# A change to a kernel

A Trainium2 kernel in raw Bass. Each change is traced through the code before it is run; then its result is given, and at the end why.

## The inputs

From the reference program:

~~~python
kernel_name = 'mk_perceiver_d2_seqx_r4_b8f390'
~~~

The reference program's inputs, by name, type and shape:

~~~text
x: float32 [16, 64, 256]
ctx_1024: float32 [16, 1601, 256]
mask_BxS_ik1: int32 [16, 64]
L0_xattn_Wq: float32 [256, 256]
L0_xattn_bq: float32 [256]
L0_xattn_Wk: float32 [256, 256]
L0_xattn_bk: float32 [256]
L0_xattn_Wv: float32 [256, 256]
L0_xattn_bv: float32 [256]
L0_xattn_Wfc: float32 [256, 256]
L0_xattn_bfc: float32 [256]
L0_attn_W_DQ: float32 [128, 16]
L0_attn_W_UQ: float32 [16, 128]
L0_attn_W_DKV: float32 [256, 16]
L0_attn_W_UKV: float32 [32, 256]
L0_attn_W_QR: float32 [64, 16]
L0_attn_W_KR: float32 [64, 16]
L0_attn_W_O: float32 [16, 16]
L0_attn_q_norm_w: float32 [16]
L0_attn_k_norm_w: float32 [16]
L0_ffn_tile_sigs: float32 [8, 32]
L0_ffn_W: float32 [8, 256, 256]
L0_ffn_b: float32 [8, 256]
L1_xattn_Wq: float32 [256, 256]
L1_xattn_bq: float32 [256]
L1_xattn_Wk: float32 [256, 256]
L1_xattn_bk: float32 [256]
L1_xattn_Wv: float32 [256, 256]
L1_xattn_bv: float32 [256]
L1_attn_W_in: float32 [2056, 256]
L1_attn_conv_w: float32 [512, 1, 4]
L1_attn_conv_b: float32 [512]
L1_attn_A_log: float32 [8, 64]
L1_attn_D: float32 [8]
L1_attn_dt_bias: float32 [8]
L1_attn_W_out: float32 [256, 512]
L1_ffn_gate_w: float32 [64, 256]
L1_ffn_gate_bias: float32 [64]
L1_ffn_We_gate: float32 [64, 256, 128]
L1_ffn_We_up: float32 [64, 256, 128]
L1_ffn_We_down: float32 [64, 128, 256]
L1_ffn_Ws_gate: float32 [256, 128]
L1_ffn_Ws_up: float32 [256, 128]
L1_ffn_Ws_down: float32 [128, 256]
~~~

## The kernel

This version passes the check below. Parts that the changes do not touch are left out, as marked.

~~~python
import math
from contextlib import ExitStack
import numpy as np
import concourse.bass as bass
from concourse import mybir
F32 = mybir.dt.float32
I32 = mybir.dt.int32
BF16 = mybir.dt.bfloat16
ALU = mybir.AluOpType
ACT = mybir.ActivationFunctionType
AX = mybir.AxisListType.X
ds = bass.ds
P = 128
B, S, D = 16, 64, 256
T = B * S
NT = T // P
DH = D // P
# ... lines 18 to 23 left out
NTILE = 8
NH, DS = 8, 64
# ... lines 26 to 31 stand in the diff
NEG = -10000000000.0
def bc(ap, axis, n):
    shape = list(ap.shape)
    shape.insert(axis, n)
    return ap.unsqueeze(axis).broadcast_to(shape)
def wait(eng, sem, value):
    if isinstance(value, int) and value <= 0:
        return
    eng.wait_ge(sem, value)
def perceiver(nc, a, out):
    with ExitStack() as ctx:
        def sb(name, shape, dt=F32, own=ctx):
            return own.enter_context(nc.sbuf_tensor(name, shape, dt))
        def sem(name):
            return ctx.enter_context(nc.semaphore(name))
        ps = ctx.enter_context(nc.psum_tensor("ps", [P, 8, 512], F32))
        xt = sb("xt", [P, NT, D])
        xn = sb("xn", [P, NT, D])
        xnT = sb("xnT", [P, DH, T])
        ident = sb("ident", [P, P])
        stats = sb("stats", [P, NT, 6])
        mv = sb("mv", [P, NT, 2])
# ... lines 54 to 61 stand in the diff
        s_stat = sem("ln_var_ready")
        s_rstd = sem("ln_rstd_ready")
# ... lines 64 to 67 left out
        def layer_norm(starts):
            r = ln_done[0]
            ln_done[0] += 1
            with nc.Block(no_gpsimd_drain=True) as block:
                @block.sync
                def _(sp):
                    starts(sp)
                @block.vector
                def _(dve):
# ... lines 77 to 86 left out
                    for j in range(NT):
                        nc.vector.tensor_scalar(xn[:, j, :], xt[:, j, :], mv[:, j, 0:1], rstd[:, j:j + 1],
                                                ALU.subtract, ALU.mult).then_inc(s_xn, 1)
                @block.gpsimd
                def _(pool):
                    pool.wait_ge(s_stat, r + 1)
                    nc.gpsimd.tensor_tensor(rstd[:], vare[:], neghalf[:, 0:NT], ALU.pow).then_inc(s_rstd, 1)
                @block.tensor
                def _(pe):
                    for j in range(NT):
                        pe.wait_ge(s_xn, r * NT + j + 1)
                        wait(pe, s_cp, r * NT + j - 3 if j > 3 else 0)
                        for h in range(DH):
                            mm = pe.transpose(ps[:, j % 4, h * P:(h + 1) * P], xn[:, j, h * P:(h + 1) * P], ident[:])
                        mm.then_inc(s_tr, 1)
                @block.scalar
                def _(act):
                    for j in range(NT):
                        act.wait_ge(s_tr, r * NT + j + 1)
                        nc.scalar.copy(xnT[:, :, j * P:(j + 1) * P],
                                       ps[:, j % 4, 0:D].rearrange("p (h t) -> p h t", h=DH)).then_inc(s_cp, 1)
        class Weights:
            def __init__(self, own, s):
                self.own, self.s, self.loads = own, s, []
            def put(self, name, shape, src, dt=F32):
                t = sb("w_" + name, shape, dt, own=self.own)
                self.loads.append((t[:], src, self.s))
                return t
            def plain(self, name, src, dt=F32):
                return self.put(name, list(a[src].shape), a[src], dt)
            def rows(self, name, src):
                n = a[src].shape[0] // P
                return self.put(name, [P, n, a[src].shape[1]], a[src].rearrange("(h p) e -> p h e", h=n))
# ... lines 120 to 144 left out
        def load_columns(eng, q, u, ctxT, s):
            eng.dma_start(ctxT[:, u, :, :, :].rearrange("p b h k -> p (b h) k"),
                          a["ctx_T"][ds(q * 4, 4), :, :].rearrange("x p k -> p x k")).then_inc(s[u], 16)
        def load_rows(eng, q, u, ctxN, s):
# ... lines 149 to 151 left out
            eng.dma_start(ctxN[0:KR, u, :, KC, :],
                          a["ctx_1024"][ds(q * 2, 2), KC * P:NK, :].rearrange("b p d -> p b d")).then_inc(s[u], 16)
# ... lines 154 to 178 left out
        def cross_attention(l, make_weights, masked):
# ... lines 180 to 225 left out
            def vec_carried(dve, n, banks):
                for e in range(DH):
                    dve.wait_ge(s_q2mm, 4 * r + 2 * n + e + 1)
                    dst = Q2T[:, e, n * 512:(n + 1) * 512]
                    if masked:
                        ins = nc.vector.tensor_tensor(dst, ps[:, banks[e], :], w["maskf"][:, n * 512:(n + 1) * 512], ALU.mult)
                    else:
                        ins = nc.vector.tensor_copy(dst, ps[:, banks[e], :])
# ... lines 234 to 246 left out
                def _(pe):
                    pe.wait_ge(s_w, w["loads"])
                    pe_queries(pe, 0, (0, 1))
                    pe_carried(pe, 0, (4, 5))
                    pe_constants(pe, 0, 2)
                @block.scalar
                def _(act):
                    act.wait_ge(s_w, w["loads"])
                    act_queries(act, 0, (0, 1))
                @block.vector
                def _(dve):
                    dve.wait_ge(s_w, w["loads"])
                    if masked:
                        nc.vector.tensor_copy(w["maskf"], w["maski"][:])
                        nc.vector.tensor_copy(w["maskcf"], w["maskci"][:])
                        dve.drain()
                        nc.vector.tensor_scalar(w["negc"][:], w["maskcf"], -NEG, NEG, ALU.mult, ALU.add)
                        dve.drain()
                    vec_carried(dve, 0, (4, 5))
                    vec_constants(dve, 0, 2)
# ... lines 267 to 278 left out
            with nc.Block(no_gpsimd_drain=True) as block:
# ... lines 280 to 431 left out
                def act_v(act, p, u):
                    if masked:
                        act.wait_ge(s_vmm, p + 1)
                        for e in range(DH):
                            ins = nc.scalar.activation(vT[:, u, e, :], ps[:, 7, D + e * P:D + (e + 1) * P], ACT.Identity,
# ... lines 437 to 490 left out
        def latent_and_ffn():
# ... lines 492 to 590 left out
            def latent_attention():
# ... lines 592 to 720 left out
                with nc.Block(no_gpsimd_drain=True) as block:
                    def spread(pool, j):
                        u = j % 2
                        wait(pool, s_sc, j - 1)
                        for b in range(2):
                            for h in range(2):
                                ins = nc.gpsimd.tensor_tensor(kz[:, u, b, h, :, :], bc(qkT[:, 2 * h + 1, (2 * j + b) * S:(2 * j + b + 1) * S], 1, 8),
# ... lines 728 to 780 left out
                    def _(dve):
                        def soft(j):
# ... lines 783 to 785 left out
                            nc.vector.scalar_tensor_tensor(sm[:, u, :, :], ps[:, 2 * u:2 * u + 2, :].rearrange("p h (x k) -> p (h x) k", k=S),
                                                           float(HD0) ** -0.5, bc(c_causal[:], 1, H0), ALU.mult, ALU.add).then_inc(s_mk, 1)
# ... lines 788 to 790 left out
                            nc.vector.tensor_tensor(sm[:, u, :, :], sm[:, u, :, :], bc(mx[:, u, :], 2, S), ALU.subtract).then_inc(s_sb, 1)
                        def norm(j):
# ... lines 793 to 798 left out
                            nc.vector.tensor_tensor(av[:, u, :, :], o[:, :, 0:HD0], bc(rden[:, u, :], 2, HD0), ALU.mult).then_inc(s_nm, 1)
# ... lines 800 to 805 left out
                    def _(act):
                        for j in range(NT):
                            u = j % 2
                            act.wait_ge(s_sb, j + 1)
                            nc.scalar.activation(sm[:, u, :, :], sm[:, u, :, :], ACT.Exp).then_inc(s_ex, 1)
                            wait(act, s_av, j - 1)
                            for g in range(2):
                                act.wait_ge(s_pt, 2 * j + g + 1)
                                nc.scalar.copy(pT[:, u, 4 * g:4 * g + 4, :],
                                               ps[:, 4 + g, :].rearrange("p (i t) -> p i t", i=4)).then_inc(s_pc, 1)
                st.close()
            def routed_ffn():
# ... lines 818 to 822 left out
                with nc.Block(no_gpsimd_drain=True) as block:
                    def mask(eng, e, h, t):
                        wait(eng, s_mm, t - 1)
                        e.tensor_tensor(xm[:, t % 2, h, :].rearrange("p (b s) -> p b s", s=S), xnT[:, h, :].rearrange("p (b s) -> p b s", s=S),
                                        bc(sel[:, t, :], 1, B), ALU.mult).then_inc(s_m[h], 1)
                    @block.gpsimd
                    def _(pool):
                        for t in range(NTILE):
                            mask(pool, nc.gpsimd, 1, t)
                        for j in range(NT):
                            nc.gpsimd.tensor_tensor(xt[:, j, :], xt[:, j, :], fbias[:], ALU.add).then_inc(s_bias, 1)
# ... lines 834 to 846 left out
                    def _(dve):
                        for t in range(NTILE):
                            mask(dve, nc.vector, 0, t)
                        for j in range(NT):
                            dve.wait_ge(s_mm, NTILE + j)
                            dve.wait_ge(s_bias, j + 1)
                            nc.vector.tensor_tensor(xt[:, j, :], xt[:, j, :], ps[:, j, 0:D], ALU.add)
# ... lines 854 to 860 left out
        def state_space():
# ... lines 862 to 893 left out
            s_cs = sem("ss_conv_gated")
# ... lines 895 to 900 stand in the diff
                def _(pe):
# ... lines 902 to 907 left out
                    for m in range(4 * CI):
# ... lines 909 to 916 left out
                        if m >= 3 * CI:
                            pe.wait_ge(s_ev, 3 * CI)
                            pe.wait_ge(s_cs, CI)
                            for j in (2 * (m - 3 * CI), 2 * (m - 3 * CI) + 1):
# ... lines 921 to 923 left out
                                mm.then_inc(s_xt, 1)
                @block.scalar
                def _(act):
# ... lines 927 to 932 left out
                    for m in range(4 * CI):
# ... lines 934 to 936 left out
                        if m < CI:
                            nc.scalar.copy(xi[:, c, :, 3:S + 3], src.rearrange("p (b s) -> p b s", s=S)).then_inc(s_ev, 1)
                        elif m < 2 * CI:
                            nc.scalar.activation(sz[:, c, :], src, ACT.Silu).then_inc(s_ev, 1)
                        else:
                            nc.scalar.copy((bT if m < 3 * CI else cT)[:, c, :], src).then_inc(s_ev, 1)
                        if 2 * CI <= m < 3 * CI:
                            act.wait_ge(s_cv, c + 1)
# ... lines 945 to 950 stand in the diff
                    dve.wait_ge(s_a, 1)
# ... lines 952 to 989 left out
                    for j in range(NT):
                        dve.wait_ge(s_xt, j + 1)
                        nc.vector.tensor_tensor(xdt[:, j, :].rearrange("p (n d) -> p n d", d=DS),
                                                ps[:, 4 + j % 4, :].rearrange("p (n d) -> p n d", d=DS),
                                                bc(dt[:, j * NH:(j + 1) * NH], 2, DS), ALU.mult).then_inc(s_xd, 1)
# ... lines 995 to 1056 left out
                def _(act):
                    for c in range(CI):
                        for j in range(NT):
                            act.wait_ge(s_sg, c * NT + j + 1)
                            wait(act, s_g, (c - 1) * NT)
                            nc.scalar.activation(dec[:, c % 2, :, j * P:(j + 1) * P].rearrange("p (a l) t -> p a l t", a=2),
                                                 ps[:, seg_banks(c, j):seg_banks(c, j) + 2, 0:3 * P].rearrange("p a (l t) -> p a l t", l=3), ACT.Exp,
                                                 scale=aneg[:, c:c + 1]).then_inc(s_e, 1)
# ... lines 1065 to 1072 left out
                def _(pool):
                    for c in range(CI):
                        factors(pool, nc.gpsimd, c, 1, cT, s_fr, range(LV) if c else range(LV // 2))
                        if c >= 1:
                            pool.wait_ge(s_yd, 2 * c)
                            nc.gpsimd.tensor_tensor(yT[:, c - 1, :], yT[:, c - 1, :], sz[:, c - 1, :], ALU.mult).then_inc(s_yz, 1)
                    pool.wait_ge(s_yd, 2 * CI)
                    nc.gpsimd.tensor_tensor(yT[:, CI - 1, :], yT[:, CI - 1, :], sz[:, CI - 1, :], ALU.mult).then_inc(s_yz, 1)
                    pool.wait_ge(s_yz, CI)
# ... lines 1082 to 1107 left out
                def _(pe):
                    for j in range(NT):
                        for c in range(CI):
                            mm = pe.matmul(ps[:, j, 0:D], yT[:, c, j * P:(j + 1) * P], wout[:, c, :], start=c == 0, stop=c == CI - 1)
                        mm.then_inc(s_o, 1)
                @block.vector
                def _(dve):
                    for j in range(NT):
                        dve.wait_ge(s_o, j + 1)
                        nc.vector.tensor_tensor(xt[:, j, :], xt[:, j, :], ps[:, j, 0:D], ALU.add)
            st.close()
        def experts():
            st = ExitStack()
            own = lambda name, shape, dt=F32: sb("moe_" + name, shape, dt, own=st)
            W = Weights(st, sem("moe_weights_loaded"))
            gw = W.rows("gw", "L1_ffn_gate_wT")
            gb = W.on_all("gb", "L1_ffn_gate_bias")
# ... lines 1125 to 1140 stand in the diff
            hi = own("hi", [P, NT * G, 7])
            lo = own("lo", [P, NT * G, 7])
# ... lines 1143 to 1149 left out
            rep = own("rep", [P, NT, E])
            cwt = own("cwt", [P, NT, E])
            tot = own("tot", [P, NT])
# ... lines 1153 to 1163 stand in the diff
            unit = own("unit", [P, E])
            slot1 = own("slot1", [P, NT, E])
            owner = own("owner", [P, 1])
            etab = own("etab", [1, P], I32)
# ... lines 1168 to 1170 left out
            hs = own("hs", [P, 2, FE])
            hh = own("hh", [P, 2, FE])
            hT = own("hT", [P, 2, FE])
# ... lines 1174 to 1176 left out
            s_gu2, s_si2, s_hh2, s_ht2, s_hc2, s_dn2, s_yc2, s_ya2 = (sem("shared_" + n) for n in (
                "gate_up", "silu", "hidden", "transposed", "copied", "down", "result_copied", "added"))
            s_ge = sem("moe_gate_exp")
            s_ch = sem("moe_chosen")
# ... lines 1181 to 1190 stand in the diff
                    for j in range(NT):
                        for h in range(DH):
                            mm = pe.matmul(ps[:, 0, j * E:(j + 1) * E], xnT[:, h, j * P:(j + 1) * P], gw[:, h, :],
                                           start=h == 0, stop=h == DH - 1)
                    mm.then_inc(s_gp, 1)
                    for j in range(NT + 2):
# ... lines 1197 to 1202 left out
                        if 1 <= j < NT + 1:
                            pe.wait_ge(s_hh2, j)
                            wait(pe, s_hc2, j - 1)
                            pe.transpose(ps[:, 6, 0:P], hh[:, (j - 1) % 2, :], ident[:]).then_inc(s_ht2, 1)
                        if j >= 2:
                            pe.wait_ge(s_hc2, j - 1)
                            wait(pe, s_yc2, j - 2)
                            pe.matmul(ps[:, 7, 0:D], hT[:, j % 2, :], wsd[:], start=True, stop=True).then_inc(s_dn2, 1)
# ... lines 1211 to 1217 left out
                    pe.matmul(ps[0:1, 3, 0:P], owner[:], ident[:], start=True, stop=True).then_inc(s_et, 1)
                @block.scalar
                def _(act):
                    act.wait_ge(s_gp, 1)
                    nc.scalar.activation(sg[:].rearrange("p j e -> p (j e)"), ps[:, 0, :], ACT.Exp, scale=-1.0).then_inc(s_ge, 1)
                    for j in range(NT + 2):
                        if j < NT:
# ... lines 1225 to 1227 left out
                            nc.scalar.activation(hs[:, j % 2, :], ps[:, 4 + j % 2, 0:FE], ACT.Silu).then_inc(s_si2, 1)
                        if 1 <= j < NT + 1:
                            act.wait_ge(s_ht2, j)
                            wait(act, s_dn2, j - 2)
                            nc.scalar.copy(hT[:, (j - 1) % 2, :], ps[:, 6, 0:P]).then_inc(s_hc2, 1)
                        if j >= 2:
                            act.wait_ge(s_dn2, j - 1)
                            wait(act, s_ya2, j - 3)
# ... lines 1236 to 1241 stand in the diff
                            wait(pool, s_ht2, j - 1)
                            nc.gpsimd.tensor_tensor(hh[:, j % 2, :], hs[:, j % 2, :], up[:, j % 2, :], ALU.mult).then_inc(s_hh2, 1)
                        if j >= 1:
                            pool.wait_ge(s_yc2, j)
                            nc.gpsimd.tensor_tensor(xt[:, j - 1, :], xt[:, j - 1, :], ysh[:, (j - 1) % 2, :], ALU.add).then_inc(s_ya2, 1)
                    pool.wait_ge(s_ya2, NT)
                @block.vector
# ... lines 1249 to 1257 stand in the diff
                    nc.vector.tensor_scalar(sg[:], sg[:], 1.0, None, ALU.add)
                    dve.drain()
# ... lines 1260 to 1303 left out
                    nc.vector.tensor_copy(chb[:], rep[:]).then_inc(s_ch, 1)
# ... lines 1305 to 1310 left out
                    nc.vector.reciprocal(tot[:], tot[:])
                    dve.drain()
# ... lines 1313 to 1331 stand in the diff
                    dve.drain()
                    nc.vector.tensor_reduce(tiles[:], cnt, AX, ALU.add)
# ... lines 1334 to 1342 left out
                    nc.vector.tensor_scalar(first[:], first[:], float(P), 1.0, ALU.mult, ALU.add)
                    dve.drain()
                    nc.vector.tensor_scalar(owner[:], owner[:], float(E - 1), None, ALU.min).then_inc(s_ow, 1)
                    nc.vector.tensor_scalar(trip[:], trip[:], 2, None, ALU.arith_shift_right)
# ... lines 1347 to 1385 stand in the diff
                    step(n, n % 4, n // 4, lambda k, n=n: n >= k)
                with eng.Fori(PEEL // 4, fours) as g:
                    for m in range(4):
                        step(g * 4 + m, m, g, lambda k: True)
                for r in range(LAG):
                    step(fours * 4 + r, r % 4, fours + r // 4, lambda k, r=r: k > r)
            def slots(m, k):
# ... lines 1393 to 1519 stand in the diff
                @block.sync
                def _(sp):
                    fours = LEAST + sp.value_load(trip[0:1, 0:1], min_val=0, max_val=MOST - LEAST)
                    for m in range(4):
                        sp.wait_ge(s_ys[m], fours * 16)
                    for j in range(NT):
                        wait(sp, s_ya, j - RING + 1)
                        sp.dma_start(yg[:, j % RING, :], y_rows[P * P + j * 8 * P:P * P + (j + 1) * 8 * P, :].rearrange("(p k) d -> p (k d)", k=8)
                                     ).then_inc(s_yg[j % RING], 16)
                @block.scalar
                def _(act):
                    for j in range(NT):
                        act.wait_ge(s_ya, j + 1)
                        act.dma_start(out.rearrange("(j b) s d -> j (b s) d", b=2)[j], xt[:, j, :]).then_inc(s_out, 16)
                    act.wait_ge(s_out, 16 * NT)
                @block.vector
# ... lines 1536 to 1545 stand in the diff
            def _(sp):
                sp.dma_start(xt[:], a["x"].rearrange("(j b) s d -> (b s) j d", b=2)).then_inc(s_x, 16)
                sp.dma_start(ident[:], a["c_ident"]).then_inc(s_const, 16)
            @block.vector
            def _(dve):
                nc.vector.memset(neghalf[:], -0.5)
            @block.tensor
            def _(pe):
                pe.wait_ge(s_const, 16)
# ... lines 1555 to 1559 left out
def _constants():
# ... lines 1561 to 1573 left out
    for l in range(LV):
# ... lines 1575 to 1577 left out
        seg.append(same & np.where(right, (tr > mid) & (tr <= tc), (tr > tc) & (tr <= mid)))
        lvl.append((tr // (2 * w) == tc // (2 * w)) & (tr % (2 * w) < w) & (tc % (2 * w) >= w))
    lvl.append(tr == tc)
    c["c_segments"] = np.concatenate(seg, 1).astype(f)
    c["c_levels"] = np.concatenate([v[:, :S] for v in lvl], 1).astype(f)
    c["c_lower"] = np.tile((np.arange(G)[None, :] < np.arange(G)[:, None]).astype(f).reshape(1, -1), (P, 1))
    c["c_iota"] = np.tile(np.arange(P, dtype=f), (P, 1))
    c["c_first"] = np.tile(np.arange(P, dtype=f) * P, (P, 1))
    c["c_next"] = c["c_first"] + f(1)
    c["c_col"] = r.astype(f)[:, None].copy()
    c["c_before"] = (r[:, None] < r[None, :]).astype(f)
    tile, row = np.broadcast_to(np.arange(NT), (P, NT)), np.broadcast_to(r[:, None], (P, NT))
    c["c_tok"] = np.stack([tile * P, row, P * P + tile * P * 8, row * 8], 2).reshape(P, 4 * NT).astype(f)
    c["c_past"] = (tile * 8 + 1).astype(f)
    c["c_spare"] = (np.arange(P)[None, :] * P + r[:, None]).astype(f)
    c["c_positions"] = np.ascontiguousarray(table.T)
    return c
def _arrays(inputs):
    t = {k: np.ascontiguousarray(v) for k, v in inputs.items()}
    lay = {}
    def column(v):
        return np.ascontiguousarray(v.reshape(-1, P).T)
    def T_(name, new):
        lay[new] = np.ascontiguousarray(np.swapaxes(t[name], -1, -2))
    for n in ("x", "ctx_1024", "mask_BxS_ik1", "L0_xattn_Wk", "L0_xattn_bfc"):
        lay[n] = t[n]
    for n in ("L0_xattn_bq", "L0_xattn_bk", "L0_xattn_bv"):
        lay[n] = column(t[n])
# ... lines 1606 to 1608 left out
        lay[n] = t[n]
    T_("L0_ffn_tile_sigs", "L0_ffn_sigsT")
    for n in ("L0_attn_W_DQ", "L0_attn_W_DKV", "L0_attn_W_KR"):
        lay[n + "8"] = np.tile(t[n], (1, 8))
    lay["L0_ffn_WT"] = np.ascontiguousarray(np.swapaxes(t["L0_ffn_W"], 1, 2)).reshape(NTILE * D, D)
    for n in ("L1_xattn_bq", "L1_xattn_bk"):
        lay[n] = column(t[n])
# ... lines 1616 to 1623 left out
    lay["L1_attn_conv_b"] = column(t["L1_attn_conv_b"])
    lay["L1_attn_A_log"] = column(t["L1_attn_A_log"].reshape(-1))
    lay["L1_attn_D2"] = np.ascontiguousarray(t["L1_attn_D"].reshape(CI, 2).T)
    lay["L1_attn_dt_bias"] = t["L1_attn_dt_bias"]
    T_("L1_attn_W_out", "L1_attn_W_outT")
    T_("L1_ffn_gate_w", "L1_ffn_gate_wT")
    lay["L1_ffn_gate_bias"] = t["L1_ffn_gate_bias"]
    gate_up = np.concatenate([t["L1_ffn_We_gate"], t["L1_ffn_We_up"]], 2).reshape(E, DH, P, 2 * FE)
    lay["moe_gate_up"] = np.ascontiguousarray(gate_up.swapaxes(1, 2)).reshape(E, P, DH * 2 * FE)
    lay["L1_ffn_We_down"] = t["L1_ffn_We_down"]
    lay["moe_shared_gu"] = np.concatenate([t["L1_ffn_Ws_gate"], t["L1_ffn_Ws_up"]], 1)
    lay["L1_ffn_Ws_down"] = t["L1_ffn_Ws_down"]
    lay["ctx_T"] = np.ascontiguousarray(np.swapaxes(t["ctx_1024"], 1, 2)).reshape(B * DH, P, NK)
    lay.update(_constants())
    return lay
# ... lines 1639 to 1648 left out
~~~

## The check

Each version is built for the chip and then run in the instruction-level simulator with its race detector on. The run must end, and the outputs must be finite and agree with the reference within bounds. A version can fail by a data race, a semaphore race, a deadlock, NaN or inf, wrong values, a read of memory that it has not written, or a refusal by the build. The simulator fills memory that was never written with NaN and refuses most reads of bytes that still belong to an earlier tile.

## Change 1, to the kernel above

~~~diff
--- before.py
+++ after.py
@@ -26,6 +26,7 @@
 CI = NH * DS // P
 LV = 6
 E, FE = 64, 128
+PW = D + 4
 G = 8
 TG = 4
 BIG = 1.0e30
@@ -54,8 +55,12 @@
         vare = sb("vare", [P, NT])
         rstd = sb("rstd", [P, NT])
         neghalf = sb("neghalf", [P, 32])
-        xn_rows = nc.dram_tensor("xn_rows", (T, D), F32).ap()
+        xg_rows = nc.dram_tensor("xg_rows", (P * P, PW), F32).ap()
         y_rows = nc.dram_tensor("y_rows", (P * P + T * 8, D), F32).ap()
+        fill = sb("fill", [P, PW])
+        s_fill = sem("moe_fill_zero")
+        s_slots = sem("moe_slots_cleared")
+        N_CLEAR = P // 8
         s_x = sem("x_loaded")
         s_const = sem("const_loaded")
         s_out = sem("out_stored")
@@ -895,6 +900,12 @@
             s_xt = sem("ss_x_transposed")
             s_xd = sem("ss_x_scaled")
             with nc.Block(no_gpsimd_drain=True) as block:
+                @block.sync
+                def _(sp):
+                    sp.wait_ge(s_fill, 1)
+                    for i in range(N_CLEAR):
+                        sp.dma_start(xg_rows[i * 8 * P:(i + 1) * 8 * P, :].rearrange("(n p) d -> p n d", p=P), bc(fill[:], 1, 8)
+                                     ).then_inc(s_slots, 16)
                 def banks(m):
                     return 2 * (m % 4) if m < 3 * CI else 2 * (m % 2)
                 @block.tensor
@@ -945,6 +956,7 @@
                             nc.scalar.activation(xc[:, c, :], xc[:, c, :], ACT.Silu).then_inc(s_cs, 1)
                 @block.vector
                 def _(dve):
+                    nc.vector.memset(fill[:], 0.0).then_inc(s_fill, 1)
                     nc.vector.memset(xi[:, :, :, 0:3].rearrange("p c b k -> p (c b) k"), 0.0)
                     dve.wait_ge(s_w, n_w)
                     nc.vector.tensor_copy(dcol[64:128, :], dcol2[64:128, :])
@@ -1125,16 +1137,12 @@
             wsgu = W.rows("wsgu", "moe_shared_gu")
             wsd = W.plain("wsd", "L1_ffn_Ws_down")
             c_lt = W.plain("c_lt", "c_lower")
-            c_iota = W.plain("c_iota", "c_iota")
             c_first = W.plain("c_first", "c_first")
-            c_next = W.plain("c_next", "c_next")
             c_col = W.plain("c_col", "c_col")
             c_before = W.plain("c_before", "c_before")
             c_tok = W.plain("c_tok", "c_tok")
-            c_past = W.plain("c_past", "c_past")
             c_spare = W.plain("c_spare", "c_spare")
             s_w, n_w = W.s, 16 * len(W.loads)
-            s_rows = sem("moe_rows_stored")
             layer_norm(lambda sp: issue(sp, W.loads))
             sg = own("sg", [P, NT, E])
             sc = own("sc", [P, NT, E])
@@ -1153,11 +1161,12 @@
             chb = own("chb", [P, NT, E], BF16)
             before = own("before", [P, P], BF16)
             ones = own("ones", [P, P], BF16)
-            tok = own("tok", [P, 2, NT, 8], BF16)
-            tab = own("tab", [P, NT, E, 4], BF16)
-            rest = own("rest", [P, NT, E])
-            allone = own("allone", [P, NT * E])
-            rank = own("rank", [P, NT, E])
+            pay = own("pay", [P, 2, NT, PW])
+            slots8 = own("slots8", [P, NT, 8])
+            slot8 = own("slot8", [P, NT, 8], I32)
+            w8 = own("w8", [P, NT, 8])
+            pick = own("pick", [P, NT, E])
+            ret = own("ret", [P, NT])
             tiles = own("tiles", [P, E])
             through = own("upto", [P, E])
             first = own("first", [P, E])
@@ -1181,10 +1190,8 @@
             s_ct = sem("moe_counted")
             s_ow = sem("moe_owner_ready")
             s_et = sem("moe_owner_turned")
+            s_sl = sem("moe_slots_ready")
             with nc.Block(no_gpsimd_drain=True) as block:
-                @block.sync
-                def _(sp):
-                    sp.dma_start(xn_rows.rearrange("(j p) d -> p j d", p=P), xn[:]).then_inc(s_rows, 16)
                 @block.tensor
                 def _(pe):
                     pe.wait_ge(s_w, n_w)
@@ -1236,6 +1243,9 @@
                             nc.scalar.copy(ysh[:, j % 2, :], ps[:, 7, 0:D]).then_inc(s_yc2, 1)
                 @block.gpsimd
                 def _(pool):
+                    for u in range(2):
+                        nc.gpsimd.tensor_copy(pay[:, u, :, 0:D], xn[:])
+                    nc.gpsimd.memset(pay[:].rearrange("p u j d -> p (u j) d")[:, :, D + 1:PW], 0.0)
                     for j in range(NT + 1):
                         if j < NT:
                             pool.wait_ge(s_si2, j + 1)
@@ -1249,9 +1259,8 @@
                 def _(dve):
                     dve.wait_ge(s_w, n_w)
                     nc.vector.tensor_copy(before[:], c_before[:])
-                    for u in range(2):
-                        nc.vector.tensor_copy(tok[:, u, :, 0:4], c_tok[:].rearrange("p (j x) -> p j x", x=4))
-                    nc.vector.memset(allone[:], 1.0)
+                    home = c_tok[:].rearrange("p (j x) -> p j x", x=4)
+                    nc.vector.tensor_tensor(ret[:], home[:, :, 2], home[:, :, 3], ALU.add)
                     nc.vector.memset(ones[:], 1.0)
                     nc.vector.memset(unit[:], 1.0)
                     dve.wait_ge(s_ge, 1)
@@ -1313,19 +1322,6 @@
                     nc.vector.tensor_scalar(tot[:], tot[:], 2.5, None, ALU.mult)
                     dve.drain()
                     nc.vector.tensor_tensor(cwt[:], cwt[:], bc(tot[:], 2, E), ALU.mult)
-                    nc.vector.tensor_tensor_scan(rank[:].rearrange("p j e -> p (j e)"), allone[:],
-                                                 rep[:].rearrange("p j e -> p (j e)"), 0.0, ALU.mult, ALU.add)
-                    dve.drain()
-                    nc.vector.tensor_tensor(tab[:, :, :, 0], rank[:], bc(c_past[:], 2, E), ALU.subtract)
-                    nc.vector.tensor_copy(tab[:, :, :, 1], cwt[:])
-                    dve.drain()
-                    nc.vector.tensor_tensor(rest[:], cwt[:], tab[:, :, :, 1], ALU.subtract)
-                    dve.drain()
-                    nc.vector.tensor_copy(tab[:, :, :, 2], rest[:])
-                    dve.drain()
-                    nc.vector.tensor_tensor(rest[:], rest[:], tab[:, :, :, 2], ALU.subtract)
-                    dve.drain()
-                    nc.vector.tensor_copy(tab[:, :, :, 3], rest[:])
                     dve.wait_ge(s_ct, 1)
                     cnt = cmp[:].rearrange("p j g h -> p (j g) h")
                     nc.vector.tensor_tensor(cnt, bc(ps[:, 2, 0:E], 2, 8), bc(c_first[:, 0:8], 1, E), ALU.is_gt)
@@ -1347,39 +1343,35 @@
                     nc.vector.tensor_tensor(slot1[:], ps[:, 1, :].rearrange("p (j e) -> p j e", e=E), bc(first[:], 1, NT), ALU.add)
                     dve.drain()
                     nc.vector.tensor_tensor(slot1[:], slot1[:], rep[:], ALU.mult)
+                    dve.drain()
+                    for j in range(NT):
+                        nc.vector.max(slots8[:, j, :], slot1[:, j, :])
                     dve.wait_ge(s_et, 1)
                     nc.vector.tensor_copy(etab[:], ps[0:1, 3, 0:P])
-            oh = own("oh", [P, 2, NT, P], BF16)
-            idx = own("idx", [P, 4], I32)
+                    dve.drain()
+                    nc.vector.tensor_scalar(slot8[:], slots8[:], -1.0, None, ALU.add).then_inc(s_sl, 1)
+            xg = own("xg", [P, 4, PW])
+            xgT = own("xgT", [P, 2, DH, P])
+            wgu = own("wgu", [P, 4, DH, 2, FE])
+            wdn = own("wdn", [P, 4, D])
+            row = own("row", [P, 4], I32)
             held = own("held", [1, 1])
-            xg = own("xg", [P, 4, D])
-            xgT = own("xgT", [P, 2, DH, P])
-            wgu = own("wgu", [P, 4, DH * 2 * FE])
-            wdn = own("wdn", [P, 4, D])
-            rowf = own("rowf", [P, P])
-            wslot = own("wslot", [P, P])
-            row = own("row", [P, 4], I32)
+            s_held = sem("tile_scatter_may_start")
             ysb = own("ysb", [P, 4, D])
-            s_held = sem("tile_gather_may_start")
-            s_oh = sem("tile_onehot")
-            s_ix = sem("tile_index_product")
-            s_ic = sem("tile_index_ready")
-            s_rw = sem("tile_result_rows_ready")
-            s_ga = [sem(f"tile_gathered{m}") for m in range(4)]
+            s_pk = sem("dispatch_return_rows")
+            s_dp = [[sem(f"dispatch_rows_sent{u}_{j}") for j in range(NT)] for u in range(2)]
+            s_xl = [sem(f"tile_rows_loaded{m}") for m in range(4)]
             s_xt = sem("tile_rows_transposed")
             s_xc = sem("tile_rowsT_copied")
             s_wl = [sem(f"tile_expert_loaded{m}") for m in range(4)]
-            s_wd = [sem(f"tile_down_loaded{m}") for m in range(4)]
             s_gu = sem("tile_gate_up")
             s_si = sem("tile_silu")
             s_hh = sem("tile_hidden")
-            s_ht = sem("tile_hidden_transposed")
-            s_hc = sem("tile_hiddenT_copied")
             s_dn = sem("tile_down")
             s_yc = sem("tile_result_copied")
             s_ys = [sem(f"tile_stored{m}") for m in range(4)]
-            PEEL = 12
-            LAG = 9
+            PEEL = 8
+            LAG = 2
             def run(eng, step):
                 fours = LEAST + eng.value_load(trip[0:1, 0:1], min_val=0, max_val=MOST - LEAST)
                 for n in range(PEEL):
@@ -1393,127 +1385,122 @@
                 return (m - k) % 4, (m - k) % 2
             def round_of(g, m, k):
                 return g - (k - m + 3) // 4 if k > m else g
+            def early(k):
+                return isinstance(k, int) and k < 4
             with nc.Block(no_gpsimd_drain=True) as block:
                 @block.tensor
                 def _(pe):
                     def step(n, m, g, live):
-                        if live(5):
-                            k, (a4, a2) = n - 5, slots(m, 5)
-                            pe.wait_ge(s_ga[a4], (round_of(g, m, 5) + 1) * 16)
+                        if live(0):
+                            k, (a4, a2) = n, slots(m, 0)
+                            pe.wait_ge(s_xl[a4], (round_of(g, m, 0) + 1) * 16)
+                            wait(pe, s_xc, k - 1)
                             for h in range(DH):
                                 mm = pe.transpose(ps[:, a2, h * P:(h + 1) * P], xg[:, a4, h * P:(h + 1) * P], ident[:])
                             mm.then_inc(s_xt, 1)
-                        if live(6):
-                            k, (a4, a2) = n - 6, slots(m, 6)
-                            pe.wait_ge(s_xc, k + 1)
-                            pe.wait_ge(s_wl[a4], (round_of(g, m, 6) + 1) * 16)
-                            for h in range(DH):
-                                mm = pe.matmul(ps[:, 2 + a2, 0:2 * FE], xgT[:, a2, h, :], wgu[:, a4, h * 2 * FE:(h + 1) * 2 * FE], start=h == 0, stop=h == DH - 1)
-                            mm.then_inc(s_gu, 1)
-                        if live(8):
-                            k, (a4, a2) = n - 8, slots(m, 8)
-                            pe.wait_ge(s_hc, k + 1)
-                            pe.wait_ge(s_wd[a4], (round_of(g, m, 8) + 1) * 16)
-                            wait(pe, s_yc, k - 1)
-                            pe.matmul(ps[:, 5 + a2, 0:D], hT[:, a2, :], wdn[:, a4, :], start=True, stop=True).then_inc(s_dn, 1)
-                        if live(7):
-                            k, (a4, a2) = n - 7, slots(m, 7)
-                            pe.wait_ge(s_hh, k + 1)
-                            pe.transpose(ps[:, 4, 0:P], hh[:, a2, :], ident[:]).then_inc(s_ht, 1)
                         if live(1):
                             k, (a4, a2) = n - 1, slots(m, 1)
-                            if isinstance(k, int) and k < 2:
-                                pe.wait_ge(s_oh, k + 1)
-                            wait(pe, s_ic, k)
-                            for j in range(NT):
-                                mm = pe.matmul(ps[:, 7, 8 * a4:8 * a4 + 8], oh[:, a2, j, :], tok[:, a2, j, :], start=j == 0, stop=j == NT - 1)
-                            mm.then_inc(s_ix, 1)
+                            pe.wait_ge(s_xc, k + 1)
+                            pe.wait_ge(s_wl[a4], (round_of(g, m, 1) + 1) * 32)
+                            wait(pe, s_hh, k - 1)
+                            for x in range(2):
+                                for h in range(DH):
+                                    mm = pe.matmul(ps[:, 2 + a2, x * P:(x + 1) * P], wgu[:, a4, h, x, :],
+                                                   xgT[:, a2, h, :], start=h == 0, stop=h == DH - 1)
+                            mm.then_inc(s_gu, 1)
+                        if live(2):
+                            k, (a4, a2) = n - 2, slots(m, 2)
+                            pe.wait_ge(s_hh, k + 1)
+                            wait(pe, s_yc, k - 1)
+                            pe.matmul(ps[:, 4 + a2, 0:D], hT[:, a2, :], wdn[:, a4, :], start=True, stop=True
+                                      ).then_inc(s_dn, 1)
                     run(pe, step)
                 @block.vector
                 def _(dve):
+                    for k in range(8):
+                        if k >= 2:
+                            for j in range(NT):
+                                dve.wait_ge(s_dp[k % 2][j], 16 * (k // 2))
+                        nc.vector.tensor_scalar(pay[:, k % 2, :, D], ret[:], float(k), None, ALU.add).then_inc(s_pk, 1)
+                        nc.vector.tensor_tensor(pick[:], slot1[:], bc(slots8[:, :, k], 2, E), ALU.is_equal)
+                        dve.drain()
+                        nc.vector.tensor_tensor(pick[:], pick[:], cwt[:], ALU.mult)
+                        dve.drain()
+                        nc.vector.tensor_reduce(w8[:, :, k], pick[:], AX, ALU.add)
+                        dve.drain()
                     def step(n, m, g, live):
-                        if live(8):
-                            k, (a4, a2) = n - 8, slots(m, 8)
-                            if not (isinstance(k, int) and k < 4):
-                                dve.wait_ge(s_ys[a4], round_of(g, m, 8) * 16)
-                            nc.vector.tensor_tensor(row[:, a4:a4 + 1], rowf[:, ds(k, 1)], c_spare[:, ds(k, 1)], ALU.max).then_inc(s_rw, 1)
-                        if live(2):
-                            k, (a4, a2) = n - 2, slots(m, 2)
-                            dve.wait_ge(s_ix, k + 1)
-                            o = 8 * a4
-                            nc.vector.tensor_reduce(wslot[:, ds(k, 1)], ps[:, 7, o + 5:o + 8], AX, ALU.add)
-                            nc.vector.tensor_reduce(rowf[:, ds(k, 1)], ps[:, 7, o + 2:o + 5], AX, ALU.add)
-                            with nc.allow_low_precision("whole numbers below 1024"):
-                                nc.vector.tensor_reduce(idx[:, a4:a4 + 1], ps[:, 7, o:o + 2], AX, ALU.add).then_inc(s_ic, 1)
                         if live(0):
-                            e = dve.value_load(etab[0:1, ds(n, 1)], min_val=0, max_val=E - 1)
-                            nc.vector.tensor_copy(tok[:, m % 2, :, 4:8].unsqueeze(2), tab[:, :, ds(e, 1), :])
-                            nc.vector.scalar_tensor_tensor(oh[:, m % 2, :, :], slot1[:, :, ds(e, 1)].broadcast_to([P, NT, P]),
-                                                           c_next[:, ds(n, 1)], bc(c_iota[:], 1, NT), ALU.subtract, ALU.is_equal
-                                                           ).then_inc(s_oh, 1)
-                        if live(6):
-                            k, (a4, a2) = n - 6, slots(m, 6)
+                            k, (a4, a2) = n, slots(m, 0)
+                            dve.wait_ge(s_xt, k + 1)
+                            wait(dve, s_gu, k - 1)
+                            if not early(k):
+                                dve.wait_ge(s_ys[a4], round_of(g, m, 0) * 16)
+                            nc.vector.tensor_tensor(row[:, a4:a4 + 1], xg[:, a4, D:D + 1], c_spare[:, ds(k, 1)], ALU.max)
+                            nc.vector.tensor_copy(xgT[:, a2, :, :], ps[:, a2, 0:D].rearrange("p (h t) -> p h t", h=DH)).then_inc(s_xc, 1)
+                        if live(1):
+                            k, (a4, a2) = n - 1, slots(m, 1)
                             dve.wait_ge(s_si, k + 1)
-                            nc.vector.scalar_tensor_tensor(hh[:, a2, :], hs[:, a2, :], wslot[:, ds(k, 1)], ps[:, 2 + a2, FE:2 * FE],
-                                                           ALU.mult, ALU.mult).then_inc(s_hh, 1)
+                            wait(dve, s_dn, k - 1)
+                            nc.vector.tensor_tensor(hT[:, a2, :], hs[:, a2, :], ps[:, 2 + a2, P:2 * P], ALU.mult).then_inc(s_hh, 1)
                     run(dve, step)
                 @block.scalar
                 def _(act):
                     def step(n, m, g, live):
-                        if live(5):
-                            k, (a4, a2) = n - 5, slots(m, 5)
-                            act.wait_ge(s_xt, k + 1)
-                            nc.scalar.copy(xgT[:, a2, :, :], ps[:, a2, 0:D].rearrange("p (h t) -> p h t", h=DH)).then_inc(s_xc, 1)
-                        if live(6):
-                            k, (a4, a2) = n - 6, slots(m, 6)
+                        if live(1):
+                            k, (a4, a2) = n - 1, slots(m, 1)
                             act.wait_ge(s_gu, k + 1)
-                            nc.scalar.activation(hs[:, a2, :], ps[:, 2 + a2, 0:FE], ACT.Silu).then_inc(s_si, 1)
-                        if live(8):
-                            k, (a4, a2) = n - 8, slots(m, 8)
+                            wait(act, s_hh, k - 1)
+                            nc.scalar.activation(hs[:, a2, :], ps[:, 2 + a2, 0:P], ACT.Silu).then_inc(s_si, 1)
+                        if live(2):
+                            k, (a4, a2) = n - 2, slots(m, 2)
                             act.wait_ge(s_dn, k + 1)
-                            if not (isinstance(k, int) and k < 4):
-                                act.wait_ge(s_ys[a4], round_of(g, m, 8) * 16)
-                            nc.scalar.copy(ysb[:, a4, :], ps[:, 5 + a2, 0:D]).then_inc(s_yc, 1)
-                        if live(7):
-                            k, (a4, a2) = n - 7, slots(m, 7)
-                            act.wait_ge(s_ht, k + 1)
-                            nc.scalar.copy(hT[:, a2, :], ps[:, 4, 0:P]).then_inc(s_hc, 1)
+                            if not early(k):
+                                act.wait_ge(s_ys[a4], round_of(g, m, 2) * 16)
+                            nc.scalar.copy(ysb[:, a4, :], ps[:, 4 + a2, 0:D]).then_inc(s_yc, 1)
                     run(act, step)
                 @block.gpsimd
                 def _(pool):
-                    pool.wait_ge(s_rows, 16)
+                    pool.wait_ge(s_slots, 16 * N_CLEAR)
+                    for k in range(8):
+                        pool.wait_ge(s_pk, k + 1)
+                        for j in range(NT):
+                            nc.gpsimd.indirect_dma_start(out=xg_rows, out_offset=bass.IndirectOffsetOnAxis(ap=slot8[:, j, k:k + 1], axis=0),
+                                                         in_=pay[:, k % 2, j, :], in_offset=None).then_inc(s_dp[k % 2][j], 16)
                     def step(n, m, g, live):
                         if live(2):
-                            pool.wait_ge(s_ic, n - 1)
-                        if live(9):
-                            pool.wait_ge(s_yc, n - 8)
-                            pool.wait_ge(s_rw, n - 8)
-                        if live(2) or live(9):
-                            wait(pool, s_held, n - 2)
+                            k, (a4, a2) = n - 2, slots(m, 2)
+                            pool.wait_ge(s_yc, k + 1)
+                            wait(pool, s_held, k)
                             nc.gpsimd.tensor_tensor(held[:], ident[0:1, 0:1], ident[0:1, 0:1], ALU.mult).then_inc(s_held, 1)
-                        if live(2):
-                            a4, a2 = slots(m, 2)
-                            nc.gpsimd.indirect_dma_start(out=xg[:, a4, :], out_offset=None, in_=xn_rows,
-                                                         in_offset=bass.IndirectOffsetOnAxis(ap=idx[:, a4:a4 + 1], axis=0)
-                                                         ).then_inc(s_ga[a4], 16)
-                        if live(9):
-                            a4, a2 = slots(m, 9)
                             nc.gpsimd.indirect_dma_start(out=y_rows, out_offset=bass.IndirectOffsetOnAxis(ap=row[:, a4:a4 + 1], axis=0),
                                                          in_=ysb[:, a4, :], in_offset=None).then_inc(s_ys[a4], 16)
                     run(pool, step)
                 @block.sync
                 def _(sp):
+                    def weights(n, m):
+                        e = sp.value_load(etab[0:1, ds(n, 1)], min_val=0, max_val=E - 1)
+                        wait(sp, s_dn, n - 3)
+                        sp.dma_start(wgu[:, m, :, :, :].rearrange("p h x f -> p (h x f)"),
+                                     a["moe_gate_up"][ds(e, 1), :, :].rearrange("o p f -> p (o f)")).then_inc(s_wl[m], 16)
+                        sp.dma_start(wdn[:, m, :], a["L1_ffn_We_down"][ds(e, 1), :, :].rearrange("o p f -> p (o f)")).then_inc(s_wl[m], 16)
+                    def rows(n, m):
+                        wait(sp, s_xc, n - 3)
+                        sp.dma_start(xg[:, m, :], xg_rows[ds(n * P, P), :]).then_inc(s_xl[m], 16)
                     def step(n, m, g, live):
-                        if live(0):
-                            e = sp.value_load(etab[0:1, ds(n, 1)], min_val=0, max_val=E - 1)
-                            wait(sp, s_gu, n - 3)
-                            sp.dma_start(wgu[:, m, :], a["moe_gate_up"][ds(e, 1), :, :].rearrange("o p f -> p (o f)")).then_inc(s_wl[m], 16)
-                            wait(sp, s_dn, n - 3)
-                            sp.dma_start(wdn[:, m, :], a["L1_ffn_We_down"][ds(e, 1), :, :].rearrange("o p f -> p (o f)")).then_inc(s_wd[m], 16)
+                        if early(n):
+                            if n == 0:
+                                for i in range(4):
+                                    weights(i, i)
+                                for j in range(NT):
+                                    for u in range(2):
+                                        sp.wait_ge(s_dp[u][j], 16 * 4)
+                            rows(n, m)
+                        elif live(0):
+                            rows(n, m)
+                            weights(n, m)
                     run(sp, step)
             RING = 3
             yg = own("yg", [P, RING, 8 * D])
-            ysum = own("ysum", [P, D])
             s_yg = [sem(f"moe_collected{r}") for r in range(RING)]
             s_ya = sem("moe_result_added")
             with nc.Block(no_gpsimd_drain=True) as block:
@@ -1536,10 +1523,11 @@
                 def _(dve):
                     for j in range(NT):
                         dve.wait_ge(s_yg[j % RING], 16 * (j // RING + 1))
-                        nc.vector.tensor_reduce(ysum[:], yg[:, j % RING, :].rearrange("p (k d) -> p d k", k=8), AX, ALU.add)
-                        dve.drain()
-                        nc.vector.tensor_tensor(xt[:, j, :], xt[:, j, :], ysum[:], ALU.add).then_inc(s_ya, 1)
-                        dve.drain()
+                        y = yg[:, j % RING, :].rearrange("p (k d) -> p k d", k=8)
+                        for k in range(8):
+                            ins = nc.vector.scalar_tensor_tensor(xt[:, j, :], y[:, k, :], w8[:, j, k:k + 1], xt[:, j, :], ALU.mult, ALU.add)
+                            dve.drain()
+                        ins.then_inc(s_ya, 1)
             st.close()
         with nc.Block(no_gpsimd_drain=True) as block:
             @block.sync
~~~

### Trace

1. The hunks in order.
- Constant `PW = D + 4` = 260.
- `xn_rows` becomes `xg_rows` (16384 x 260). New `fill` [P,260], `s_fill`, `s_slots`, `N_CLEAR = 16`.
- The state-space block gains a sync program of 16 clearing DMAs. The vector program there gains `memset(fill)`.
- The expert weights lose `c_iota`, `c_next` and `c_past`. `s_rows` goes.
- `tok, tab, rest, allone, rank` go. `pay, slots8, slot8, w8, pick, ret` come, with `s_sl`.
- The sync store of `xn` goes. Pool fills `pay`. Vector writes `ret`, loses the rank and table code, and gains `max` and `slot8`.
- The tile pipeline is rewritten: PSUM banks 0-1, 2-3, 4-5; semaphores `s_pk`, `s_dp[2][8]`, `s_xl[4]`, a doubled `s_wl`; `PEEL` 8, `LAG` 2.
- The collecting block weights each of eight rows by `w8`.

2. Clearing. `xg_rows[i*8*P:(i+1)*8*P]` covers 1024 rows, so 16 trips cover 16384. The source is `bc(fill[:], 1, 8)`, shape [128,8,260], matching the destination. Sync waits `s_fill` 1, which the memset raises. The total is 256, and pool waits `16 * N_CLEAR` = 256. Could a partial count satisfy that wait? It is the full sum, so every DMA has landed. `fill` is owned by `ctx` and never rewritten in the printed lines, so the flight may cross block ends.

3. Who fills `pay`? Pool copies `xn` into columns 0..255 and zeroes 257..259; vector writes column 256. The three sets do not overlap. With `no_gpsimd_drain=True`, is pool finished before another block reads it? Pool's last wait is `pool.wait_ge(s_ya2, NT)`, on a later pool instruction. The Trainium skill's GPSIMD reference says a core starts instruction N+1 only after its own share of N, and completion needs all eight cores. Completion of the last add therefore covers the copies.

4. Slots. `slot1` is base + rank + 1 for a chosen expert and 0 otherwise, after the multiply by `rep`. A `dve.drain()` precedes `nc.vector.max(slots8[:, j, :], slot1[:, j, :])`, which reads 64 fp32 and writes 8. Does every token have exactly eight nonzero slots? The removed `c_past` = tile*8+1 and the 8*T rows of `y_rows` say eight. Another drain comes before `slot8 = slots8 - 1`, I32, in 0..16383. The removed compare against `c_next` = n*128+1 plus column number confirms the minus one. Slots differ between experts, so `is_equal` picks one.

5. Dispatch loop. For k=0, `pay[:,0,:,256] = ret + 0`, with `ret` = 16384 + tile*1024 + row*8; the largest value is 24575, exact in fp32. k=1 uses half 1. k=2 waits `s_dp[0][j]` 16 for all eight j, so the k=0 DMAs have read their source. k=6 waits 48, k=7 waits 48. Pool issues DMA k after `s_pk` k+1, hence one DMA per `s_dp` is in flight. The skill's DMA page warns about two sharing a semaphore; that does not arise here. Destination rows are distinct, so no duplicate index appears.

6. `pick` is written, drained, multiplied, drained, reduced into `w8[:, :, k]`, drained. Inputs `cwt` and `slots8` come from the previous block. Shapes are [128,8,64] to [128,8]. Nothing is stale.

7. Sync start. At n=0 it loads weights 0..3, waits each `s_dp[u][j]` at 64 (four DMAs per half: correct), then `rows(0,0)`. Pool had waited `s_slots`, so clear, scatter and read are chained. Does this wait close a cycle? Vector and pool need nothing from sync during the eight dispatch trips, so it opens. Steps 1..3 load rows only; from 4 on rows and weights.

8. Row loads, n=4: wait `s_xc` 1, meaning tile 0 was transposed by PE and its column 256 read by vector before the `xgT` copy. Slot 0 is free. `s_xl[0]` reaches 32 at round 1, and PE waits (1+1)*16. Weights n=4: wait `s_dn` 1, after all PE reads of slot 0. Two DMAs raise `s_wl` by 32 and PE waits (round+1)*32, the full sum.

9. PE at n=5: transpose of tile 5 into bank 1 after `s_xc` 4 (tile 3 copied). Gate/up of tile 4 into bank 2 after `s_hh` 3 (tile 2 consumed, and silu precedes it). Down of tile 3 into bank 5 after `s_yc` 2 (tile 1 copied). ACT and vector both read bank 2+a2; do they collide? Vector waits `s_si` k+1 first. PE writes the other bank of the pair meanwhile.

10. Two groups in one bank: x=0 finishes with h=1 before x=1 starts with h=0. The PSUM page says the first flag clears bits and not data, so the gate half survives. Operands: `wgu[:, a4, h, x, :]` is [128 d,128 f], `xgT` [128 d,128 tokens]; the result is hidden transposed. `hT` as lhsT with `wdn` [128 f,256] gives token rows. The host layout of `moe_gate_up` is (h, 2*FE), agreeing with (h x f).

11. Reuse of SBUF: `xgT` waits `s_gu` k-1, `hs` waits `s_hh` k-1, `hT` waits `s_dn` k-1, `ysb` and `row` wait `s_ys[a4]` at round*16. Pool no longer waits a row semaphore. Does `s_yc` cover `row`? The row write precedes the copy that raises `s_xc`; then PE, ACT, vector, PE, ACT follow. It covers it, since vector is FIFO.

12. A middle trip, n=4g+1: `round_of(g,1,2)` = g-1 and slot 3, right for tile 4g-1. At the end, r=0 runs k=1 and 2, and r=1 runs k=2; every tile completes. For a cycle test, vector at step n waits for the scatter of n-4, which needs vector step n-3 only. PE step n needs vector work of step n-1 at most. `s_held` waits k before its increment to k+1. No cycle.

13. An empty slot has column 256 = 0, so `max` with `c_spare` gives k*128+p, unique. Its data are zeros, giving zero results. Real rows carry at least 16384 and win.

14. Collecting: row token*8+k meets `w8[:, j, k:k+1]`, a legal [P,1] scalar. Each accumulation is drained. `s_ya` rises on the k=7 instruction, after all reads of that ring slot, and the output DMA waits for it.

15. Resources. Expert buffers plus `fill` grow about 20592 - 17712 = 2880 bytes per partition; the total cannot be formed from the printed parts. State space gains 1040. Semaphores gain 20 and lose 11; the total is not shown. Left-out lines could still name a removed buffer; nothing printed does.

16. Weighing. No fault was found. The riskiest access is the load of `xg_rows` after 64 indirect scatters, closed by `sp.wait_ge(s_dp[u][j], 16 * 4)`. What remains is unseen space and semaphore totals. The forecast is a pass.

Verdict before the run: it passes the check (chance of passing: 82 in 100).

### Result

The version passed the check. It also gave the right result on a Trainium2 chip.

## Why change 1 passed

A near version failed with a semaphore race:

~~~text
SemaphoreRace: DVE (I-6651) waits for semaphore $214 dispatch_rows_sent0 >= 16, which can be met by Pool (I-6987) (incremented it to 16) and also by Pool (I-7012) (incremented it to 32): on hardware the wait may pass after either.
~~~

From that version to this one (the hunks that bear on the fault; 14 others are left out):

~~~diff
--- before.py
+++ after.py
@@ -1357,5 +1360,5 @@
             ysb = own("ysb", [P, 4, D])
             s_pk = sem("dispatch_return_rows")
-            s_dp = [sem(f"dispatch_rows_sent{j}") for j in range(NT)]
+            s_dp = [[sem(f"dispatch_rows_sent{u}_{j}") for j in range(NT)] for u in range(2)]
             s_xl = [sem(f"tile_rows_loaded{m}") for m in range(4)]
             s_xt = sem("tile_rows_transposed")
@@ -1418,6 +1421,6 @@
                         if k >= 2:
                             for j in range(NT):
-                                dve.wait_ge(s_dp[j], 16 * (k - 1))
-                        nc.vector.tensor_copy(payi[:, k % 2, :, D], c_ret[:].rearrange("p (j k) -> p j k", k=8)[:, :, k]).then_inc(s_pk, 1)
+                                dve.wait_ge(s_dp[k % 2][j], 16 * (k // 2))
+                        nc.vector.tensor_scalar(pay[:, k % 2, :, D], ret[:], float(k), None, ALU.add).then_inc(s_pk, 1)
                         nc.vector.tensor_tensor(pick[:], slot1[:], bc(slots8[:, :, k], 2, E), ALU.is_equal)
                         dve.drain()
@@ -1463,5 +1466,5 @@
                         for j in range(NT):
                             nc.gpsimd.indirect_dma_start(out=xg_rows, out_offset=bass.IndirectOffsetOnAxis(ap=slot8[:, j, k:k + 1], axis=0),
-                                                         in_=pay[:, k % 2, j, :], in_offset=None).then_inc(s_dp[j], 16)
+                                                         in_=pay[:, k % 2, j, :], in_offset=None).then_inc(s_dp[k % 2][j], 16)
                     def step(n, m, g, live):
                         if live(2):
@@ -1488,5 +1493,6 @@
                                     weights(i, i)
                                 for j in range(NT):
-                                    sp.wait_ge(s_dp[j], 16 * 8)
+                                    for u in range(2):
+                                        sp.wait_ge(s_dp[u][j], 16 * 4)
                             rows(n, m)
                         elif live(0):
~~~

The riskiest place is the reuse of a `pay` half. When vector reaches the wait before it rewrites column `D` of `pay[:, k % 2]` for k=2, the scatters of k=0 and k=1 may both be in flight, because `s_pk` reaches 2 with no wait on them.

The near version counted both on one `s_dp[j]` and waited `16 * (k - 1)`, so 16 at k=2. The message says that `dispatch_rows_sent0 >= 16` can be met by Pool I-6987 or by I-7012, likely the k=0 and k=1 scatters of j=0. The Trainium skill's DMA page gives the rule: with two DMAs in flight on one semaphore, the later one's early engine completions can fill the count. The k=0 source could then be overwritten unread; that harm on a chip is likely, but not run.

Here `.then_inc(s_dp[k % 2][j], 16)` separates the halves, and `dve.wait_ge(s_dp[k % 2][j], 16 * (k // 2))` asks for every increment issued so far on that semaphore. The k=2 scatter waits `s_pk` 3, which vector raises only after that wait, so each semaphore has one DMA in flight. Sync's `16 * 4` per half is the full sum of four scatters, so row loads follow all 64. The simulator pass and the separate chip run both agree.

The trace in hindsight. The forecast was right. Step 5 decided it: it finds one DMA in flight per `s_dp`, and step 7 adds the full sum of 64. Step 15 is false in "Semaphores gain 20 and lose 11": by name the diff adds 24 and removes 15, with the same net of 9. Its 2880 bytes recount correctly. Step 4's eight nonzero slots per token rested on left-out lines and an inference from `c_past`. The pass settles that doubt for the test's inputs, and the open space and semaphore totals for this build.

To carry over. When DMAs from a two-slot source buffer are counted for slot reuse, check whether DMAs of both slots can be in flight on one semaphore; each increment that a wait on its own slot's semaphore does not count should be ordered after that wait or after the increments that the wait counts.
